# A change to a kernel

A Trainium2 kernel in raw Bass. Each change is traced through the code before it is run; then its result is given, and at the end why.

## The inputs

The reference program's inputs, by name, type and shape:

~~~text
x: float32 [1250, 1024]
src: int32 [41250]
dst: int32 [41250]
edge_weight: float32 [41250]
L0_gnn_bias: float32 [1024]
L0_mix_W_qkv: float32 [1024, 3072]
L0_mix_qn_w: float32 [1024]
L0_mix_kn_w: float32 [1024]
L0_mix_W_out: float32 [1024, 1024]
L0_mix_b_out: float32 [1024]
L0_ffn_norm_scale: float32 [1024]
L0_ffn_gate_w: float32 [1024, 8]
L0_ffn_gate_b: float32 [8]
L0_ffn_mlp1_w: float32 [8, 1024, 512]
L0_ffn_mlp1_b: float32 [8, 512]
L0_ffn_mlp2_w: float32 [8, 256, 1024]
L0_ffn_mlp2_b: float32 [8, 1024]
~~~

## The kernel

This version passes the check below. Parts that the changes do not touch are left out, as marked.

~~~python
from contextlib import ExitStack
import concourse.bass as bass
from concourse import mybir
F32 = mybir.dt.float32
F16 = mybir.dt.float16
I32 = mybir.dt.int32
U32 = mybir.dt.uint32
ALU = mybir.AluOpType
ACT = mybir.ActivationFunctionType
AX = mybir.AxisListType
ENG = mybir.EngineType
P = 128
N, D = 1250, 1024
TT = 125
NT = N // TT
KT = D // P
# ... lines 17 to 19 left out
E, HID = 8, 256
# ... lines 21 to 29 left out
STEPS = (GROUPS + 2) * G
# ... lines 31 to 43 left out
BLOCKS = (2 * N + E * (P - 1)) // P
SX = 32.0
SW = 256.0
ST = 16.0
# ... lines 48 to 52 left out
A_AT = 40000
# ... lines 54 to 57 left out
def build_gps_layer(nc, x, edges, gnn_bias, w_qkv, qn_w, kn_w, w_flat, b_out,
# ... lines 59 to 63 left out
    with ExitStack() as ctx:
        arena = ctx.enter_context(nc.sbuf_tensor("arena", [P, TOP // 4], F32))
        bank = [ctx.enter_context(nc.psum_tensor(f"bank{b}", [P, 512], F32)) for b in range(6)]
        windows = ctx.enter_context(nc.psum_tensor("windows", [P, G * P], F32))
        bank += [windows[:, 0:512], windows[:, 512:1024]]
        sem = lambda name: ctx.enter_context(nc.semaphore(name))
# ... lines 70 to 84 left out
        class Place:
            def __init__(self, at, end):
                self.at, self.end = at, end
            def __call__(self, shape, dt=F32):
                n = 2 if dt == F16 else 4
                for s in shape:
                    n *= s
                v = view(self.at, shape, dt)
                self.at += -(-n // 32) * 32
                assert self.at <= self.end, (self.at, self.end)
                return v
        S = Place(S_AT, TOP)
        ident = S([P])
        ones = S([P])
        upper = S([P])
# ... lines 100 to 140 left out
        w_first = C([3]); w_last = C([3]); ends_i = C([3, 2], I32); n_win = C([3]); first = C([3])
        past = C([3]); shift = C([3])
        pick = C([3, STEPS], F16)
        step_iota = C([STEPS])
        win_pick = C([3, STEPS], F16)
        win_f = C([STEPS])
        wsc = C([STEPS])
        B = Place(B_AT, C_AT)
        part = [B([2, HALF], F16) for _ in range(2)]
        wide = [view(one_hot_at, [PIECE]), view(stage_at, [PIECE]), view(B_AT, [PIECE]), view(xs_late_at, [PIECE])]
        knw = B([D])
        kw = B([512])
        kt_ = [B([D], F16) for _ in range(2)]
        vt_ = [B([PAIRS, 130], F16) for _ in range(2)]
        junk = B([512], F16)
        xs = [B([D]) for _ in range(2)] + xs_late
        B.at = B_AT + 2 * PIECE * 4
        acc_lo_part += [B([8 * P], F16) for _ in range(2)]
        wo = view(B_AT, [2, KT, D], F16)
        acc_hi_part = view(table_at, [WINDOWS // 8, 8 * P], F16)
        T = Place(table_at, TOP)
        xm = [T([D]) for _ in range(2)]
        tm = [T([D]) for _ in range(2)]
        xn2 = T([D])
        tt = T([KT, TT])
        logits = T([NT, E]); top_v = T([NT, E]); top_i = T([NT, E], U32)
        quarter.append(T([QUARTER]))
        quarter_part.append(T([2, QUARTER], F16))
        after_quarter = T.at
        bias_b = T([D]); scale_b = T([D])
        gate_f = T([KT * E])
        gate_bias = T([E])
        Q = Place(stage_at, after_quarter)
        usq = [Q([GW]) for _ in range(2)]
        qss = Q([3, GW])
        wg = view(C_AT, [2, KT, D], F16)
        slot_off = [B_AT, XNT_AT, A_AT + 40000]
        eslot = [(view(o, [2, KT * 512], F16), view(o + 16384, [2, 2 * D], F16)) for o in slot_off]
        arena16 = arena[:, :].bitcast(F16)
        C = Place(C_AT, S_AT)
        bias = C([3 * BIAS])
        T = C
        hb = T([2 * HID]); glu = T([HID]); lin = T([HID]); sg = T([HID]); act = T([HID])
        actT = T([2, 2, P], F16)
        blk_i = T([BLOCKS], I32); bias_i = T([BLOCKS], I32); exp_i = T([BLOCKS], I32); base_i = T([E + 1], I32)
        T2 = Place(table_at, TOP)
        rows = [T2([D]) for _ in range(2)]
        row_idx = [T2([1], I32) for _ in range(2)]
# ... lines 189 to 208 stand in the diff
        xt_psum = sem("xt_psum"); xt_hi = sem("xt_hi"); xt_done = sem("xt_done")
        wide_in = [sem(f"wide_in{b}") for b in range(4)]
        wkv_hi = sem("wkv_hi"); wkv_lo = sem("wkv_lo")
        stage_in = [sem(f"stage_in{h}") for h in range(2)]
# ... lines 213 to 223 left out
        qk_ready = sem("qk_ready"); q_sq = sem("q_sq"); m_mm = sem("m_mm"); m_hi = sem("m_hi"); m_done = sem("m_done")
# ... lines 225 to 232 left out
        xb_ready = sem("xb_ready"); mix_mm = sem("mix_mm"); x1_half = sem("x1_half")
        xn2_ready = sem("xn2_ready"); base_ready = sem("base_ready")
        base_out = [sem(f"base_out{h}") for h in range(2)]
        sd2_ready = sem("sd2_ready"); stat2_ready = sem("stat2_ready")
        t_ready = sem("t_ready")
# ... lines 238 to 244 stand in the diff
        row_in = [sem(f"row_in{h}") for h in range(2)]; idx_ready = sem("idx_ready")
        rt_psum = sem("rt_psum"); rt_hi = sem("rt_hi"); rt_done = sem("rt_done")
        h_mm = sem("h_mm"); h_evac = sem("h_evac"); glu_ready = sem("glu_ready"); sg_ready = sem("sg_ready")
        act_ready = sem("act_ready"); at_psum = sem("at_psum"); a_hi = sem("a_hi"); a_done = sem("a_done")
        y_mm = sem("y_mm"); y_ready = sem("y_ready")
        y_scaled = sem("y_scaled"); y_added = sem("y_added"); to_ready = sem("to_ready")
        probs_ready = sem("probs_ready"); prob_mm = sem("prob_mm"); p_ready = sem("p_ready")
# ... lines 252 to 254 left out
        START = 1
        class Steps:
            def __init__(self, eng, s):
                self.eng, self.s, self.base, self.n = eng, s, 0, 0
            def done(self, ins):
                self.n += 1
                ins.then_inc(self.s, 1)
                self.eng.wait_ge(self.s, self.base + self.n)
            def enter(self, i, per):
                self.start = self.base + self.n if not hasattr(self, "start") else self.start
                self.base, self.n, self.per = self.start + i * per, 0, per
            def leave(self, iters):
                assert self.n == self.per, (self.n, self.per)
                self.base, self.n = self.start + iters * self.per, 0
# ... lines 269 to 271 left out
        def tok(i, n=TT):
            return bass.ds(i * TT, n)
# ... lines 274 to 291 left out
        Q_AT = {}
        for u in range(11):
            if u in (1, 3, 5, 7, 9, 10):
                Q_AT[u, "mid"] = KV_GROUPS + len(Q_AT)
# ... lines 296 to 301 stand in the diff
            for a, b in ((0, 112), (112, TT)):
                eng.dma_start(to[a:b], frm[a:b]).then_inc(s, 16)
        def row_of(rows3, i):
            return rows3[bass.ds(i, 1)].rearrange("o p d -> (o p) d")
# ... lines 306 to 320 left out
        def _(sp):
# ... lines 322 to 325 left out
            def load_wkv(m):
# ... lines 327 to 329 left out
                sp.dma_start(wide_part(m), kv_rows[:, 4 * below:4 * below + 4, D + q * 512:D + (q + 1) * 512]).then_inc(wide_in[m % 4], 16)
# ... lines 331 to 356 left out
            def load_wq(t, h):
                if t > 0:
                    sp.wait_ge(q_mm, 6 * t + 3 * h - 3)
                for hl in range(2):
                    sp.dma_start(wq[h][:, hl].rearrange("p k c -> p (k c)"), split_dram[hl, t, :, h * D:(h + 1) * D]).then_inc(wq_in[h], 16)
            def load_wo(hl):
                for m in range(N_PIECE_O):
                    sp.dma_start(wo[:, hl, 2 * m:2 * m + 2, :], split_dram[hl, N_PIECE_Q + m].rearrange("p (k c) -> p k c", c=D)).then_inc(wo_in[hl], 16)
            def load_wg():
                for half in range(2):
                    for hl in range(2):
                        sp.dma_start(wg[:, hl, :, half * 512:half * 512 + 512],
                                     wg_dram[hl].rearrange("(k p c) -> p k c", p=P, c=D)[:, :, half * 512:half * 512 + 512]).then_inc(wg_in[half], 16)
# ... lines 370 to 406 left out
            sp.dma_start(gate_f, gate_w).then_inc(mixc_in, 16)
            sp.dma_start(gate_bias, gate_b.partition_broadcast(P)).then_inc(mixc_in, 16)
# ... lines 409 to 449 left out
            def load_bias(e, s):
                at = e % 3 * BIAS
                sp.dma_start(bias[:, at:at + 2 * HID], mlp1_b[e * 2 * HID:(e + 1) * 2 * HID].partition_broadcast(P)).then_inc(s, 16)
                sp.dma_start(bias[:, at + 2 * HID:at + BIAS], mlp2_b[e * D:(e + 1) * D].partition_broadcast(P)).then_inc(s, 16)
            sp.wait_ge(mix_mm, 2 * NT)
# ... lines 455 to 462 left out
            sp.wait_ge(spare_in, 16)
            for h in range(2):
                sp.wait_ge(quarter_out[h], 16 * QUARTERS)
            sp.sem_inc(t_whole, 1)
# ... lines 467 to 472 stand in the diff
                sp.sem_inc(expert_ready, 1)
            sp.wait_ge(count_in, 1)
            for e in range(3, E):
                done = sp.value_load(base_i[0:1, e - 2:e - 1], min_val=1, max_val=BLOCKS)
                sp.wait_ge(y_ready, START + done)
# ... lines 478 to 483 left out
        def _(pool):
            st = Steps(pool, pool_step)
            for s in (at_done,):
                pool.sem_inc(s, START)
            st.done(pool.memset(ident, 0.0))
            pool.affine_select(out=ident, in_=ident, pattern=[[-1, P]], compare_op=ALU.not_equal, fill=1.0,
                               base=0, channel_multiplier=1).then_inc(consts, 1)
            pool.memset(ones, 1.0).then_inc(consts, 1)
            st.done(pool.memset(upper, 1.0))
            pool.affine_select(out=upper, in_=upper, pattern=[[1, P]], compare_op=ALU.is_gt, fill=0.0,
                               base=0, channel_multiplier=-1).then_inc(consts, 1)
            pool.iota(step_iota, [[1, STEPS]], base=0, channel_multiplier=0,
                      allow_small_or_imprecise_dtypes=True).then_inc(consts, 1)
            pool.iota(col_iota, [[1, P], [0, 2]], base=0, channel_multiplier=0,
                      allow_small_or_imprecise_dtypes=True).then_inc(consts, 1)
            pool.memset(zeros, 0.0).then_inc(consts, 1)
            for tile_, v in ((eps_x, EPS_LN / (SX * SX)), (eps_k, EPS_Q * 65536.0), (eps_den, 64e-12 * EPS_Q),
                             (eps_b, EPS_LN), (eps_t, EPS_T / (ST * ST))):
                pool.memset(tile_, v).then_inc(consts, 1)
# ... lines 503 to 505 left out
            pool.wait_ge(kv_used, START + NT)
# ... lines 507 to 511 left out
            def attend_lo(j, g, unit):
                pool.wait_ge(at_hi, unit + 1)
                pool.tensor_tensor(ut16[:, j, bass.ds(2 * g + 1, 1), :].rearrange("p o n -> p (o n)"), att[j % 2],
                                   ut16[:, j, bass.ds(2 * g, 1), :].rearrange("p o n -> p (o n)"), ALU.subtract).then_inc(at_done, 1)
# ... lines 516 to 518 left out
            pool.tensor_tensor(bias_b, bias_b, tm[1], ALU.add).then_inc(mixc_ready, 1)
            pool.wait_ge(mixc_ready, 1)
            def mix_in(i, h, t):
                pool.wait_ge(xm_in[h], 32 * (t + 1))
                pool.tensor_tensor(xm[h][0:TT], xm[h][0:TT], bias_b[0:TT], ALU.add).then_inc(xb_ready, 1)
            def mix_out(i, h):
                pool.wait_ge(t_ready, i + 1)
                pool.tensor_tensor(xm[h][0:TT], xm[h][0:TT], xn2[0:TT], ALU.add).then_inc(base_ready, 1)
# ... lines 527 to 536 left out
            for t in range(1, NT // 2 - 1):
                for h in range(2):
                    i = 2 * t + h
                    attend_lo(4 * h, t + 1, PAIRS * (t + 1) + 4 * h)
                    mix_out(i - 1, 1 - h)
# ... lines 542 to 554 stand in the diff
                for c, at in enumerate(([o // 2 for o in slot_off], [0, BIAS, 2 * BIAS])):
                    pool.memset(moves[:, c, e:e + 1], float(at[(e + 1) % 3] - at[e % 3])).then_inc(route_iota, 1)
            pool.wait_ge(tokens_ready, 1)
            pool.wait_ge(t_whole, 1)
            def gather(b, s):
                pool.tensor_copy(row_idx[s], tok_of[:, bass.ds(b, 1)]).then_inc(idx_ready, 1)
                pool.wait_ge(idx_ready, b + 1)
                apart(pool)
                pool.indirect_dma_start(out=rows[s], out_offset=None, in_=t_dram,
                                        in_offset=bass.IndirectOffsetOnAxis(ap=row_idx[s], axis=0)).then_inc(row_in[s], 16)
            def add_block(b, s):
                pool.tensor_copy(to_idx[s], to_of[:, bass.ds(b, 1)]).then_inc(to_ready, 1)
# ... lines 567 to 571 left out
                pool.indirect_dma_start(out=out, out_offset=bass.IndirectOffsetOnAxis(ap=to_idx[s], axis=0), in_=ysb[s], in_offset=None,
                                        compute_op=ALU.add).then_inc(y_added, 16)
# ... lines 574 to 590 left out
        def _(pe):
            for s in (kv_used, gate_mm):
                pe.sem_inc(s, START)
            pe.wait_ge(consts, 11)
            rows_of = [P, P, LAST_ROWS]
            def first_counts():
                pe.wait_ge(table_step, 1)
                for r in range(3):
                    for q in range(r):
                        pe.matmul(bank[7][:, r:r + 1], ones[0:rows_of[q], :], n_win[0:rows_of[q], q:q + 1], start=(q == 0), stop=False)
                    mm = pe.matmul(bank[7][:, r:r + 1], upper[0:rows_of[r], :], n_win[0:rows_of[r], r:r + 1], start=(r == 0), stop=True)
                mm.then_inc(table_mm, 1)
            def table_column(c, b):
                terms = ((dst8, src_hi), (lo_c,), (ew_hi, ew_lo), (None,))[c]
                for r in range(3):
                    n = rows_of[r]
                    for term in terms:
                        lhs, rhs = (ones16[0:n, :], win_pick) if c == 3 else (term[0:n, r, :], pick)
                        mm = pe.matmul(bank[b][:, 0:STEPS], lhs, rhs[0:n, r, :], start=(r == 0 and term is terms[0]), stop=(r == 2 and term is terms[-1]))
                mm.then_inc(table_mm, 1)
            def xt_half(i, half):
                o = bank[xt_bank(i, half)]
                for k in range(4):
                    mm = pe.transpose(o[:, k * TT:(k + 1) * TT], xs[i % 4][0:TT, (4 * half + k) * P:(4 * half + k + 1) * P], ident[0:TT, 0:TT])
                mm.then_inc(xt_psum, 1)
            def kv_unit(i, b, c0, lower=None):
                for k in range(KT):
# ... lines 618 to 621 left out
                    for n, (l, r) in enumerate(((0, 0), (0, 1), (1, 0))):
                        mm = pe.matmul(bank[b][0:TT, :], xt[:, l, k, tok(i)], wkv[:, r, k, c0:c0 + 512],
                                       start=(k == 0 and n == 0), stop=(k == KT - 1 and n == 2))
                mm.then_inc(kv_mm, 1)
            def kv_sums():
                for p in range(PAIRS):
                    for l, r in ((0, 0), (0, 1), (1, 0)):
                        mm = pe.matmul(bank[3 + p // 3][:, (p % 3) * 130:(p % 3) * 130 + 129], kt_[l][0:TT, p * P:(p + 1) * P],
                                       vt_[r][0:TT, p, 0:129], start=False, stop=False, skip_group_check=True)
                mm.then_inc(kv_used, 1)
            def step_slots(n):
                _, slot = nc.values_load_multi_w_load_instructions(
# ... lines 634 to 636 left out
            def steps(n, zero_with=None, slot=None):
# ... lines 638 to 647 left out
                for j in range(G):
# ... lines 649 to 651 left out
                    mm = pe.matmul(o, key_lo, lo, start=False, stop=False, skip_group_check=True)
# ... lines 653 to 717 left out
            def kv_turn():
                pe.wait_ge(kvn_ready, 1)
                for p in range(PAIRS):
                    mm = pe.transpose(bank[3 + p // 4][:, (p % 4) * P:(p % 4 + 1) * P], kvn[:, p, :], ident)
                mm.then_inc(kvt_psum, 1)
            def wo_fold(n):
# ... lines 724 to 730 left out
                for c, (l, r) in enumerate(((0, 0), (0, 1), (1, 0))):
                    mm = pe.matmul(bank[fold_bank(n)][:, :], kvt[:, l, k * P:(k + 1) * P], wo[:, r, k, half * 512:half * 512 + 512], start=(c == 0), stop=(c == 2))
# ... lines 733 to 743 left out
            def q_units(t, first=False, last=False):
                for u in range(6):
# ... lines 746 to 750 left out
                    for k in range(KT):
# ... lines 752 to 755 left out
                        for c, (l, r) in enumerate(((0, 0), (1, 0), (0, 1))):
                            mm = pe.matmul(bank[u % 3][:, 0:n], wq[h][:, l, k, :], xt[:, r, k, a:a + n],
                                           start=(k == 0 and c == 0), stop=(k == KT - 1 and c == 2))
                    mm.then_inc(q_mm, 1)
# ... lines 760 to 782 left out
            def attend_part(t, h, o, half, a, b):
                c0 = half * 512
                for k in range(a, b):
                    for c, (l, r) in enumerate(((0, 0), (0, 1), (1, 0))):
                        mm = pe.matmul(o[half][0:TT, :], ut16[:, k, bass.ds(2 * t + l, 1), h * TT:(h + 1) * TT].rearrange("p o n -> p (o n)"),
                                       wo[:, r, k, c0:c0 + 512], start=False, stop=(k == KT - 1 and c == 2))
                if b == KT:
                    mm.then_inc(mix_mm, 1)
            pe.wait_ge(acc_done, START + GROUPS)
            pe.wait_ge(wg_in[0], 32)
            pe.wait_ge(q_evac, START + 3 * KT)
# ... lines 794 to 800 left out
            pe.wait_ge(at_f, START + 4)
# ... lines 802 to 807 left out
            pe.wait_ge(at_done, START + PAIRS)
# ... lines 809 to 811 left out
            def mix_tile(i, h, t, attend=True):
# ... lines 813 to 817 left out
                if h == 0:
                    pe.wait_ge(at_done, START + PAIRS * (t + 1))
# ... lines 820 to 824 left out
            def gate_tile(i, h):
                pe.wait_ge(t_ready, i + 1)
                if not (isinstance(i, int) and i == 0):
                    pe.wait_ge(tt_done, 2 * i)
                for k in range(KT):
                    mm = pe.transpose(bank[4 + k // 4][:, (k % 4) * TT:(k % 4 + 1) * TT], tm[h][0:TT, k * P:(k + 1) * P], ident[0:TT, 0:TT])
# ... lines 831 to 852 stand in the diff
            mm.then_inc(token_mm, 1)
            pe.wait_ge(probs_ready, 1)
            for u in range(2 * NT):
                for c in range(2):
                    mm = pe.matmul(bank[1][:, 0:BLOCKS], place_hot[0:TT, u, :], block_p[0:TT, c, u, :], start=(u == 0 and c == 0), stop=(u == 2 * NT - 1 and c == 1))
            mm.then_inc(prob_mm, 1)
            def row_T(b, s, q):
                pe.wait_ge(row_in[s], 16 * (q + 1))
                for k in range(KT):
                    mm = pe.transpose(bank[2 + 2 * s + k // 4][:, (k % 4) * P:(k % 4 + 1) * P], rows[s][:, k * P:(k + 1) * P], ident)
                mm.then_inc(rt_psum, 1)
            def up(b, s, off, half):
# ... lines 865 to 867 left out
                for k in range(4 * half, 4 * half + 4):
                    for c, (l, r) in enumerate(((0, 0), (0, 1), (1, 0))):
                        mm = pe.matmul(bank[6][:, :], rowT[s][:, l, k, :], arena16[:, bass.ds(off + (r * KT + k) * 512, 512)],
                                       start=(k == 0 and c == 0), stop=(k == KT - 1 and c == 2))
                if half == 1:
                    mm.then_inc(h_mm, 1)
            def act_T(b):
                pe.wait_ge(act_ready, b + 1)
                for k in range(2):
                    mm = pe.transpose(bank[7][:, k * P:(k + 1) * P], act[:, k * P:(k + 1) * P], ident)
                mm.then_inc(at_psum, 1)
            def down(b):
                off = pe.value_load(blk_i[0:1, bass.ds(b, 1)], min_val=0, max_val=TOP // 2 - 12288)
                pe.wait_ge(a_done, b + 1)
                pe.wait_ge(y_ready, START + b)
                for half in range(2):
                    for k in range(2):
                        for c, (l, r) in enumerate(((0, 0), (0, 1), (1, 0))):
                            mm = pe.matmul(bank[half][:, :], actT[:, l, k, :], arena16[:, bass.ds(off + 8192 + r * 2048 + k * D + half * 512, 512)],
                                           start=(k == 0 and c == 0), stop=(k == 1 and c == 2))
                mm.then_inc(y_mm, 1)
            def expert_block(b, s, q, first=False, last=False):
                off = pe.value_load(blk_i[0:1, bass.ds(b, 1)], min_val=0, max_val=TOP // 2 - 12288)
                need = pe.value_load(exp_i[0:1, bass.ds(b, 1)], min_val=0, max_val=E)
# ... lines 892 to 911 left out
        def _(act_e):
            a_ = act_e
            st = Steps(a_, act_step)
            for s in (q_evac,):
                a_.sem_inc(s, START)
# ... lines 917 to 924 left out
            def row_sums(i):
# ... lines 926 to 929 left out
                a_.activation(st_[:, 1:2], st_[:, 0:1], ACT.Copy, scale=-1.0 / D).then_inc(row_mean, 1)
# ... lines 931 to 1187 left out
        def _(v):
# ... lines 1189 to 1214 left out
            def window_picks():
# ... lines 1216 to 1219 left out
                for r in range(3):
                    st.done(v.tensor_scalar(pick[:, r, :], step_iota, first[:, r:r + 1], None, ALU.is_ge))
                    st.done(v.scalar_tensor_tensor(pick[:, r, :], step_iota, past[:, r:r + 1], pick[:, r, :], ALU.is_lt, ALU.mult))
                    ins = v.scalar_tensor_tensor(win_pick[:, r, :], step_iota, shift[:, r:r + 1], pick[:, r, :], ALU.add, ALU.mult)
# ... lines 1224 to 1278 left out
            def accumulate(n):
                s = n % 2
                _, at = nc.values_load_multi_w_load_instructions(
# ... lines 1282 to 1396 left out
            def key_sums():
                v.wait_ge(kv_used, START + NT)
                for b in range(3):
                    n = min(3, PAIRS - 3 * b)
                    ins = v.tensor_scalar(ks_sum[:, 3 * b:3 * b + n], bank[3 + b][:, 0:390].rearrange("p (a b) -> p a b", b=130)[:, 0:n, P], 2.0 ** -12, 1e-30,
# ... lines 1402 to 1407 left out
                for b in range(3):
                    n = min(3, PAIRS - 3 * b)
                    for r0 in (0, 64):
                        ins = v.tensor_tensor(kvn[r0:r0 + 64, 3 * b:3 * b + n, r0:r0 + 64],
# ... lines 1412 to 1414 left out
            def kvt_lo():
                for b in range(2):
                    c = slice(4 * b * P, 4 * (b + 1) * P)
                    v.wait_ge(kvt_hi, b + 1)
                    ins = v.tensor_tensor(kvt[:, 1, c], bank[3 + b][:, :], kvt[:, 0, c], ALU.subtract)
                ins.then_inc(kvt_ready, 1)
            def fold_lo(n):
# ... lines 1422 to 1424 left out
                v.scalar_tensor_tensor(wo[:, 1, k, c], bank[fold_bank(n)][:, :], FOLD, wo[:, 0, k, c], ALU.mult, ALU.subtract).then_inc(m_done, 1)
            def acc_part_lo(k):
                v.wait_ge(acc_hi, k + 1)
                v.tensor_tensor(acc_lo_part[k], w_acc[:, k * D:(k + 1) * D], acc_hi_part[:, k, :], ALU.subtract).then_inc(acc_lo, 1)
            def q_unit(t, u):
# ... lines 1430 to 1432 left out
                v.wait_ge(q_split, START + 6 * t + u)
                v.tensor_tensor(qss[:, g, 0:n], qss[:, g, 0:n], usq[u % 2][:, 0:n], ALU.add).then_inc(q_split, 1)
            def attend_unit(j, g, unit):
# ... lines 1436 to 1440 left out
                if unit >= 2:
                    v.wait_ge(at_done, START + unit - 1)
                st.done(v.tensor_tensor(a, o[:, 0:AW], eps_row[:, cols], ALU.add))
# ... lines 1444 to 1470 left out
            def add_half(i, h, half):
# ... lines 1472 to 1474 left out
                v.wait_ge(mix_mm, 2 * i + half + 1)
                v.scalar_tensor_tensor(xm[h][0:TT, c], o[0:TT, :], 1.0 / (SX * SW), xm[h][0:TT, c], ALU.mult, ALU.add).then_inc(x1_half, 1)
            def mix_norm(i, t, h):
# ... lines 1478 to 1486 left out
                v.tensor_scalar(xn2[0:TT], xm[h][0:TT], ln_mv[0:TT, h, 0:1], ln_rs[0:TT, h, :], ALU.subtract, ALU.mult).then_inc(xn2_ready, 1)
                v.wait_ge(sd2_ready, 2 * i + 2)
                st.done(v.reciprocal(tiny[0:TT, 2:3], tiny[0:TT, 1:2]))
                v.wait_ge(t_out[h], 32 * t)
                v.wait_ge(xn2_ready, i + 1)
# ... lines 1492 to 1499 stand in the diff
            for j in range(2):
                attend_unit(j, 1, PAIRS + j)
            for half in range(2):
# ... lines 1503 to 1510 left out
            for i in range(2, NT - 2):
                t, h = divmod(i, 2)
                unit = PAIRS * (t + 1) + 4 * h
                qs = list(quarters(i))
                attend_unit(4 * h, t + 1, unit)
# ... lines 1516 to 1521 stand in the diff
                attend_unit(4 * h + 2, t + 1, unit + 2)
                quarter_split(qs[2])
                add_half(i, h, 0)
                attend_unit(4 * h + 3, t + 1, unit + 3)
                quarter_split(qs[3])
                add_half(i, h, 1)
                for q in qs[4:]:
                    quarter_split(q)
# ... lines 1530 to 1537 stand in the diff
                add_half(i, i % 2, 1)
                for q in quarters(i, 4):
# ... lines 1540 to 1608 stand in the diff
            st.done(v.tensor_tensor(prob[0:TT, 1, :], pe_[0:TT], prob[0:TT, 0, :], ALU.mult))
            st.done(v.tensor_copy(p_hl[0:TT, 0, :], flat(prob[0:TT])))
            st.done(v.tensor_tensor(p_hl[0:TT, 1, :], flat(prob[0:TT]), p_hl[0:TT, 0, :], ALU.subtract))
            for c in range(2):
                ins = v.tensor_tensor(block_p[0:TT, c], block_hot[0:TT], p_hl[0:TT, c, :].unsqueeze(2).to_broadcast([TT, 2 * NT, BLOCKS]), ALU.mult)
            ins.then_inc(probs_ready, 1)
            v.wait_ge(prob_mm, 1)
            st.done(v.tensor_copy(p_of, bank[1][:, 0:BLOCKS]))
            v.sem_inc(p_ready, 1)
            def row_lo(b, s):
                for q in range(2):
                    v.wait_ge(rt_hi, 2 * b + q + 1)
                    ins = v.tensor_tensor(rowT[s][:, 1, 4 * q:4 * q + 4, :], bank[2 + 2 * s + q][:, :].rearrange("p (k n) -> p k n", n=P),
                                          rowT[s][:, 0, 4 * q:4 * q + 4, :], ALU.subtract)
                ins.then_inc(rt_done, 1)
            def swiglu(b):
                at = v.value_load(bias_i[0:1, bass.ds(b, 1)], min_val=0, max_val=2 * BIAS)
                v.wait_ge(h_mm, b + 1)
                v.scalar_tensor_tensor(hb, bank[6][:, :], 1.0 / (ST * SW), bias[:, bass.ds(at, 2 * HID)], ALU.mult, ALU.add).then_inc(h_evac, 1)
# ... lines 1628 to 1631 left out
                st.done(v.scalar_tensor_tensor(lin, lin, 1.0, glu, ALU.add, ALU.mult))
# ... lines 1633 to 1635 left out
            def act_lo(b):
                v.wait_ge(a_hi, b + 1)
                v.tensor_tensor(actT[:, 1, :, :], bank[7][:, 0:2 * P].rearrange("p (k n) -> p k n", n=P), actT[:, 0, :, :], ALU.subtract).then_inc(a_done, 1)
            def evac_y(b, s):
                at = v.value_load(bias_i[0:1, bass.ds(b, 1)], min_val=0, max_val=2 * BIAS)
# ... lines 1641 to 1643 left out
                for half in range(2):
                    ins = v.scalar_tensor_tensor(ysb[s][:, half * 512:half * 512 + 512], bank[half][:, :], 1.0 / (SX * SW),
                                                 bias[:, bass.ds(at + 2 * HID + half * 512, 512)], ALU.mult, ALU.add)
                ins.then_inc(y_ready, 1)
# ... lines 1648 to 1708 left out
~~~

## The check

Each version is built for the chip and then run in the instruction-level simulator with its race detector on. The run must end, and the outputs must be finite and agree with the reference within bounds. A version can fail by a data race, a semaphore race, a deadlock, NaN or inf, wrong values, a read of memory that it has not written, or a refusal by the build. The simulator fills memory that was never written with NaN and refuses most reads of bytes that still belong to an earlier tile.

## Change 1, to the kernel above

~~~diff
--- before.py
+++ after.py
@@ -189,20 +189,21 @@
         rowT = [T2([2, KT, P], F16) for _ in range(2)]
         ysb = [T2([D]) for _ in range(2)]
         to_idx = [T2([1], I32) for _ in range(2)]
+        W = Place(A_AT + 40000, A_AT + 40000 + 8 * D)
+        e_iota = W([NT, E]); idx_f = W([NT, E]); oh = [W([NT, E]) for _ in range(2)]; both = W([NT, E]); run = W([NT + 1, E])
+        slot_f = W([2, NT]); slot_i = W([2, NT], I32); slot_p = W([2, 2, NT], I32); slot_pf = W([2, 2, NT])
+        place_iota = W([P]); place_hot = W([2 * NT, P], F16)
         R = Place(24576, A_AT)
-        oh = [R([NT, E]) for _ in range(2)]
-        both = R([NT, E]); rank = R([NT, E]); tot = R([NT, E]); pre = R([NT, E])
-        cnt = R([E]); cnt_i = R([E], I32); nblk = R([E]); cum = R([E + 1])
+        cnt_i = R([E], I32); nblk = R([E]); cum = R([E + 1]); steps_of = R([E + 1, E]); upto = R([E + 1, E]); cum_of = R([2 * NT]); cum_hot = [R([NT, E]) for _ in range(2)]; block_f = R([2 * NT])
         ge = R([BLOCKS, E - 1]); moved = R([BLOCKS, E - 1]); moves = R([2, E - 1])
-        e_iota = R([NT, E]); b_iota = R([BLOCKS]); expf = R([BLOCKS]); expf2 = R([BLOCKS]); offf = R([2, BLOCKS])
-        slot_f = R([2 * NT]); slot_i = R([2 * NT], I32); tok_of = R([BLOCKS], I32)
+        b_iota = R([BLOCKS]); expf = R([BLOCKS]); expf2 = R([BLOCKS]); offf = R([2, BLOCKS])
+        tok_of = R([BLOCKS], I32)
         to_of = R([BLOCKS], I32); p_of = R([BLOCKS]); tok_f = R([BLOCKS]); empty = R([BLOCKS]); spare_row = R([1])
-        slot_p = R([2, 2 * NT], I32); slot_pf = R([2, 2 * NT])
-        place_iota = R([P]); token_f = R([NT])
-        place_hot = R([2 * NT, P], F16); block_token = R([2 * NT, BLOCKS], F16); block_hot = R([2 * NT, BLOCKS])
+        token_f = R([NT])
+        block_token = R([2 * NT, BLOCKS], F16); block_hot = R([2 * NT, BLOCKS])
         R2 = Place(A_AT, A_AT + 40000)
         block_p = R2([2, 2 * NT, BLOCKS], F16); p_hl = R2([2, 2 * NT], F16)
-        prob = R([2, NT]); pe_ = R([NT]); pden = R([NT]); idx_f = R([NT, E])
+        prob = R([2, NT]); pe_ = R([NT]); pden = R([NT])
         passed = sem("passed"); table_in = sem("table_in"); consts = sem("consts")
         x_in = [sem(f"x_in{b}") for b in range(4)]
         xn_first = sem("xn_first"); xn_ready = sem("xn_ready"); row_sum = sem("row_sum"); row_mean = sem("row_mean"); row_sq = sem("row_sq"); row_var = sem("row_var"); row_sd = sem("row_sd"); row_rs = sem("row_rs"); stat_ready = sem("stat_ready"); sd_ready = sem("sd_ready")
@@ -238,7 +239,7 @@
         t_out = [sem(f"t_out{h}") for h in range(2)]
         tt_psum = sem("tt_psum"); tt_done = sem("tt_done")
         gate_mm = sem("gate_mm"); gate_done = sem("gate_done")
-        route_iota = sem("route_iota"); route_mm = sem("route_mm")
+        route_iota = sem("route_iota"); rank_iota = sem("rank_iota"); rank_mm = sem("rank_mm"); route_mm = sem("route_mm")
         count_in = sem("count_in"); route_exp = sem("route_exp"); pexp_in = sem("pexp_in")
         slots_ready = sem("slots_ready"); token_mm = sem("token_mm"); tokens_ready = sem("tokens_ready")
         w_slot_in = sem("w_slot_in"); expert_ready = sem("expert_ready")
@@ -296,6 +297,7 @@
             Q_AT[u, "end"] = KV_GROUPS + len(Q_AT)
         assert len(Q_AT) == Q_GROUPS
         FIRST_SPLIT = 11
+        FIRST_RANKS = NT - 3
         def splits(unit):
             return range(max(3 * (unit - FIRST_SPLIT), 0), min(3 * (unit - FIRST_SPLIT) + 3, KT))
         def tile_dma(eng, to, frm, s):
@@ -467,6 +469,8 @@
             sp.wait_ge(gate_done, START + NT)
             sp.wait_ge(row_in[1], 16)
             for e in (1, 2):
+                if e == 2:
+                    sp.wait_ge(prob_mm, 1)
                 load_expert(e, w_slot_in)
                 load_bias(e, w_slot_in)
                 sp.wait_ge(w_slot_in, 128 * (e + 1))
@@ -542,13 +546,15 @@
                     for j in range(4 * h + 1, 4 * h + 4):
                         attend_lo(j, t + 1, PAIRS * (t + 1) + j)
                     mix_in(i + 1, 1 - h, (i + 1) // 2)
+            pool.wait_ge(m_mm, 2 * KT)
+            pool.iota(e_iota, [[0, NT], [1, E]], base=0, channel_multiplier=0, allow_small_or_imprecise_dtypes=True).then_inc(rank_iota, 1)
+            pool.iota(place_iota, [[1, P]], base=0, channel_multiplier=0, allow_small_or_imprecise_dtypes=True).then_inc(rank_iota, 1)
             mix_out(NT - 3, 1)
             mix_out(NT - 2, 0)
             mix_in(NT - 1, 1, NT // 2 - 1)
             mix_out(NT - 1, 1)
             pool.wait_ge(mix_mm, 2 * NT)
-            for tile_, pattern, mult in ((e_iota, [[0, NT], [1, E]], 0), (b_iota, [[1, BLOCKS]], 0),
-                                         (place_iota, [[1, P]], 0), (token_f, [[TT, NT]], 1), (spare_row, [[1, 1]], 1)):
+            for tile_, pattern, mult in ((b_iota, [[1, BLOCKS]], 0), (token_f, [[TT, NT]], 1), (spare_row, [[1, 1]], 1)):
                 pool.iota(tile_, pattern, base=1 if tile_ is token_f else N + 1 if tile_ is spare_row else 0, channel_multiplier=mult,
                           allow_small_or_imprecise_dtypes=True).then_inc(route_iota, 1)
             for e in range(E - 1):
@@ -831,22 +837,28 @@
                 mm.then_inc(tt_psum, 1)
             def gate_logits(i):
                 pe.wait_ge(tt_done, 2 * (i + 1))
-                pe.wait_ge(gate_done, START + i)
+                pe.wait_ge(gate_done, START + max(i - 1, 0))
                 for k in range(KT):
-                    mm = pe.matmul(bank[6][0:TT, 0:E], tt[:, k, :], gate_f[:, k * E:(k + 1) * E], start=(k == 0), stop=(k == KT - 1))
+                    mm = pe.matmul(bank[6][0:TT, i % 2 * E:i % 2 * E + E], tt[:, k, :], gate_f[:, k * E:(k + 1) * E], start=(k == 0), stop=(k == KT - 1))
                 mm.then_inc(gate_mm, 1)
+            def ranks(a, b):
+                o, flat = bank[7][0:TT, a * E:b * E], lambda v: v[0:TT, a:b].rearrange("p a b -> p (a b)")
+                pe.matmul(o, upper[0:TT, 0:TT], flat(both), start=True, stop=False)
+                return pe.matmul(o, ones[0:TT, 0:TT], flat(run), start=False, stop=True)
             gate_tile(0, 0)
             pe.wait_ge(mixc_in, 80)
             for i in range(2, NT):
                 mix_tile(i, i % 2, i // 2, attend=i < NT - 2)
                 gate_logits(i - 2)
                 gate_tile(i - 1, 1 - i % 2)
+            pe.wait_ge(route_mm, 1)
+            ranks(0, FIRST_RANKS).then_inc(rank_mm, 1)
             gate_logits(NT - 2)
             gate_tile(NT - 1, 1)
             gate_logits(NT - 1)
-            pe.wait_ge(route_mm, 1)
-            pe.matmul(bank[0][0:TT, 0:NT * E], upper[0:TT, 0:TT], both[0:TT].rearrange("p a b -> p (a b)"), start=True, stop=True)
-            pe.matmul(bank[1][:, 0:NT * E], ones[0:TT, :], both[0:TT].rearrange("p a b -> p (a b)"), start=True, stop=True).then_inc(route_mm, 1)
+            pe.wait_ge(route_mm, 2)
+            pe.matmul(bank[1][:, 0:E], ones[0:TT, :], run[0:TT, NT, :], start=True, stop=True).then_inc(rank_mm, 1)
+            ranks(FIRST_RANKS, NT).then_inc(rank_mm, 1)
             pe.wait_ge(slots_ready, 1)
             for u in range(2 * NT):
                 mm = pe.matmul(bank[4][:, 0:BLOCKS], place_hot[0:TT, u, :], block_token[0:TT, u, :], start=(u == 0), stop=(u == 2 * NT - 1))
@@ -1492,8 +1504,43 @@
                 v.scalar_tensor_tensor(tm[h][0:TT], xn2[0:TT], tiny[0:TT, 2:3], scale_b[0:TT], ALU.mult, ALU.mult).then_inc(t_ready, 1)
             def gate(i):
                 v.wait_ge(gate_mm, START + i + 1)
-                v.scalar_tensor_tensor(logits[0:TT, bass.ds(i, 1), :].rearrange("p a b -> p (a b)"), bank[6][0:TT, 0:E], 1.0 / ST, gate_bias[0:TT],
+                v.scalar_tensor_tensor(logits[0:TT, i, :], bank[6][0:TT, i % 2 * E:i % 2 * E + E], 1.0 / ST, gate_bias[0:TT],
                                        ALU.mult, ALU.add).then_inc(gate_done, 1)
+            def top_two(a, b):
+                v.wait_ge(gate_done, START + b)
+                for i in range(a, b):
+                    ins = v.max(top_v[0:TT, i, :], logits[0:TT, i, :])
+                st.done(ins)
+                for i in range(a, b):
+                    ins = v.max_index(top_i[0:TT, i, :], top_v[0:TT, i, :], logits[0:TT, i, :])
+                st.done(ins)
+            def choices(a, b):
+                st.done(v.tensor_copy(idx_f[0:TT, a:b], top_i[0:TT, a:b]))
+                for c in range(2):
+                    ins = v.tensor_tensor(oh[c][0:TT, a:b], e_iota[0:TT, a:b], idx_f[0:TT, a:b, c:c + 1].to_broadcast([TT, b - a, E]), ALU.is_equal)
+                st.done(ins)
+                ins = v.tensor_tensor(both[0:TT, a:b], oh[0][0:TT, a:b], oh[1][0:TT, a:b], ALU.add)
+                for i in range(a, b):
+                    st.done(ins)
+                    ins = v.tensor_tensor(run[0:TT, i + 1, :], run[0:TT, i, :], both[0:TT, i, :], ALU.add)
+                ins.then_inc(route_mm, 1)
+            def places(a, b):
+                for c in range(2):
+                    ins = v.tensor_tensor(cum_hot[c][0:TT, a:b], oh[c][0:TT, a:b], bank[7][0:TT, a * E:b * E].rearrange("p (a b) -> p a b", b=E), ALU.mult)
+                st.done(ins)
+                for c in range(2):
+                    ins = v.tensor_reduce(slot_f[0:TT, c, a:b], cum_hot[c][0:TT, a:b], AX.X, ALU.add)
+                st.done(ins)
+                st.done(v.tensor_copy(slot_i[0:TT, :, a:b], slot_f[0:TT, :, a:b]))
+                v.tensor_scalar(slot_p[0:TT, 0, :, a:b], slot_i[0:TT, :, a:b], P - 1, None, ALU.bitwise_and)
+                st.done(v.tensor_scalar(slot_p[0:TT, 1, :, a:b], slot_i[0:TT, :, a:b], 7, None, ALU.logical_shift_right))
+                for q in range(2):
+                    ins = v.tensor_copy(slot_pf[0:TT, q, :, a:b], slot_p[0:TT, q, :, a:b])
+                st.done(ins)
+                for c in range(2):
+                    ins = v.tensor_tensor(place_hot[0:TT, c * NT + a:c * NT + b], place_iota[0:TT].unsqueeze(1).to_broadcast([TT, b - a, P]),
+                                          slot_pf[0:TT, 0, c, a:b].unsqueeze(2).to_broadcast([TT, b - a, P]), ALU.is_equal)
+                return ins
             def quarter_split(q):
                 v.wait_ge(quarter_hi, q + 1)
                 v.scalar_tensor_tensor(quarter_part[q % 2][:, 1, :], quarter[q % 2], SW, quarter_part[q % 2][:, 0, :], ALU.mult, ALU.subtract).then_inc(quarter_lo, 1)
@@ -1516,6 +1563,7 @@
                 mix_norm(i - 1, (i - 1) // 2, 1 - h)
                 if i > 2:
                     gate(i - 3)
+                    top_two(i - 3, i - 2)
                 quarter_split(qs[0])
                 attend_unit(4 * h + 1, t + 1, unit + 1)
                 quarter_split(qs[1])
@@ -1530,8 +1578,13 @@
             for i in range(NT - 2, NT):
                 mix_norm(i - 1, (i - 1) // 2, 1 - i % 2)
                 gate(i - 3)
+                top_two(i - 3, i - 2)
                 for q in quarters(i, 0, 3):
                     quarter_split(q)
+                if i == NT - 1:
+                    v.wait_ge(rank_iota, 2)
+                    st.done(v.memset(run[:, 0, :], 0.0))
+                    choices(0, FIRST_RANKS)
                 add_half(i, i % 2, 0)
                 for q in quarters(i, 3, 4):
                     quarter_split(q)
@@ -1540,69 +1593,56 @@
                     quarter_split(q)
             mix_norm(NT - 1, NT // 2 - 1, 1)
             gate(NT - 3)
+            v.wait_ge(rank_mm, 1)
+            v.wait_ge(mix_mm, 2 * NT)
+            places(0, FIRST_RANKS)
             gate(NT - 2)
+            top_two(NT - 3, NT - 1)
+            v.wait_ge(route_iota, 3 + 2 * (E - 1))
+            v.memset(cum[:, 0:1], 0.0)
+            st.done(v.tensor_tensor(upto, b_iota[:, 0:E + 1].unsqueeze(2).to_broadcast([P, E + 1, E]), e_iota[:, 0:1, :].to_broadcast([P, E + 1, E]), ALU.is_gt))
             gate(NT - 1)
-            v.wait_ge(gate_done, START + NT)
-            v.wait_ge(route_iota, 5 + 2 * (E - 1))
-            for i in range(NT):
-                ins = v.max(top_v[0:TT, i, :], logits[0:TT, i, :])
+            top_two(NT - 1, NT)
+            choices(FIRST_RANKS, NT)
+            v.tensor_tensor(pe_[0:TT], top_v[0:TT, :, 1], top_v[0:TT, :, 0], ALU.subtract).then_inc(route_exp, 1)
+            v.wait_ge(rank_mm, 2)
+            st.done(v.tensor_scalar(cnt_i, bank[1][:, 0:E], float(P - 1), None, ALU.add))
+            st.done(v.tensor_scalar(cnt_i, cnt_i, 7, None, ALU.logical_shift_right))
+            st.done(v.tensor_scalar(nblk, cnt_i, 1.0, None, ALU.max))
+            st.done(v.tensor_tensor(steps_of, upto, nblk.unsqueeze(1).to_broadcast([P, E + 1, E]), ALU.mult))
+            st.done(v.tensor_reduce(cum, steps_of, AX.X, ALU.add))
+            v.wait_ge(rank_mm, 3)
+            places(FIRST_RANKS, NT)
+            for c in range(2):
+                ins = v.tensor_tensor(cum_hot[c][0:TT], oh[c][0:TT], cum[0:TT, 0:E].unsqueeze(1).to_broadcast([TT, NT, E]), ALU.mult)
             st.done(ins)
-            for i in range(NT):
-                ins = v.max_index(top_i[0:TT, i, :], top_v[0:TT, i, :], logits[0:TT, i, :])
+            for c in range(2):
+                ins = v.tensor_reduce(cum_of[0:TT, c * NT:(c + 1) * NT], cum_hot[c][0:TT], AX.X, ALU.add)
             st.done(ins)
-            v.tensor_tensor(pe_[0:TT], top_v[0:TT, :, 1], top_v[0:TT, :, 0], ALU.subtract).then_inc(route_exp, 1)
-            st.done(v.tensor_copy(flat(idx_f[0:TT]), flat(top_i[0:TT])))
+            st.done(v.tensor_tensor(block_f[0:TT], cum_of[0:TT], slot_pf[0:TT, 1].rearrange("p a b -> p (a b)"), ALU.add))
+            st.done(v.tensor_tensor(block_hot[0:TT], b_iota[0:TT].unsqueeze(1).to_broadcast([TT, 2 * NT, BLOCKS]),
+                                    block_f[0:TT].unsqueeze(2).to_broadcast([TT, 2 * NT, BLOCKS]), ALU.is_equal))
             for c in range(2):
-                ins = v.tensor_tensor(oh[c][0:TT], e_iota[0:TT], idx_f[0:TT, :, c:c + 1].to_broadcast([TT, NT, E]), ALU.is_equal)
-            st.done(ins)
-            v.tensor_tensor(flat(both[0:TT]), flat(oh[0][0:TT]), flat(oh[1][0:TT]), ALU.add).then_inc(route_mm, 1)
-            v.wait_ge(route_mm, 2)
-            v.memset(pre[:, 0, :], 0.0)
-            st.done(v.tensor_copy(flat(tot), bank[1][:, 0:NT * E]))
-            for i in range(1, NT):
-                st.done(v.tensor_tensor(pre[:, i, :], pre[:, i - 1, :], tot[:, i - 1, :], ALU.add))
-            st.done(v.tensor_tensor(cnt, pre[:, NT - 1, :], tot[:, NT - 1, :], ALU.add))
-            st.done(v.tensor_scalar(cnt_i, cnt, float(P - 1), None, ALU.add))
-            st.done(v.tensor_scalar(cnt_i, cnt_i, 7, None, ALU.logical_shift_right))
-            v.memset(cum[:, 0:1], 0.0)
-            st.done(v.tensor_scalar(nblk, cnt_i, 1.0, None, ALU.max))
-            for e in range(E):
-                st.done(v.tensor_tensor(cum[:, e + 1:e + 2], cum[:, e:e + 1], nblk[:, e:e + 1], ALU.add))
+                ins = v.tensor_tensor(block_token[0:TT, c * NT:(c + 1) * NT], block_hot[0:TT, c * NT:(c + 1) * NT],
+                                      token_f[0:TT].unsqueeze(2).to_broadcast([TT, NT, BLOCKS]), ALU.mult)
+            ins.then_inc(slots_ready, 1)
             v.tensor_copy(base_i, cum)
             v.memset(offf[:, 1, :], 0.0)
             v.memset(offf[:, 0, :], float(slot_off[0] // 2))
             st.done(v.tensor_tensor(ge, b_iota.unsqueeze(2).to_broadcast([P, BLOCKS, E - 1]),
                                     cum[:, 1:E].unsqueeze(1).to_broadcast([P, BLOCKS, E - 1]), ALU.is_ge))
             st.done(v.tensor_reduce(expf, ge, AX.X, ALU.add))
+            v.wait_ge(token_mm, 1)
+            v.tensor_scalar(tok_of, bank[4][:, 0:BLOCKS], -1.0, 0.0, ALU.add, ALU.max).then_inc(tokens_ready, 1)
+            st.done(v.tensor_copy(tok_f, bank[4][:, 0:BLOCKS]))
+            st.done(v.tensor_scalar(empty, tok_f, 0.5, spare_row, ALU.is_lt, ALU.mult))
+            v.scalar_tensor_tensor(to_of, tok_f, -1.0, empty, ALU.add, ALU.add)
             for c, to in enumerate((blk_i, bias_i)):
                 st.done(v.tensor_tensor(moved, ge, moves[:, c:c + 1, :].to_broadcast([P, BLOCKS, E - 1]), ALU.mult))
                 st.done(v.tensor_reduce(expf2, moved, AX.X, ALU.add))
                 v.tensor_tensor(to, expf2, offf[:, c, :], ALU.add)
             st.done(v.tensor_copy(exp_i, expf))
             v.sem_inc(count_in, 1)
-            st.done(v.tensor_tensor(flat(rank[0:TT]), bank[0][0:TT, 0:NT * E], flat(pre[0:TT]), ALU.add))
-            st.done(v.scalar_tensor_tensor(rank[0:TT], cum[0:TT, 0:E].unsqueeze(1).to_broadcast([TT, NT, E]), float(P), rank[0:TT], ALU.mult, ALU.add))
-            for c in range(2):
-                st.done(v.tensor_tensor(flat(oh[c][0:TT]), flat(oh[c][0:TT]), flat(rank[0:TT]), ALU.mult))
-                ins = v.tensor_reduce(slot_f[0:TT, c * NT:(c + 1) * NT], oh[c][0:TT], AX.X, ALU.add)
-            st.done(ins)
-            st.done(v.tensor_copy(slot_i[0:TT], slot_f[0:TT]))
-            v.tensor_scalar(slot_p[0:TT, 0, :], slot_i[0:TT], P - 1, None, ALU.bitwise_and)
-            st.done(v.tensor_scalar(slot_p[0:TT, 1, :], slot_i[0:TT], 7, None, ALU.logical_shift_right))
-            st.done(v.tensor_copy(flat(slot_pf[0:TT]), flat(slot_p[0:TT])))
-            v.tensor_tensor(place_hot[0:TT], place_iota[0:TT].unsqueeze(1).to_broadcast([TT, 2 * NT, P]),
-                            slot_pf[0:TT, 0, :].unsqueeze(2).to_broadcast([TT, 2 * NT, P]), ALU.is_equal)
-            st.done(v.tensor_tensor(block_hot[0:TT], b_iota[0:TT].unsqueeze(1).to_broadcast([TT, 2 * NT, BLOCKS]),
-                                    slot_pf[0:TT, 1, :].unsqueeze(2).to_broadcast([TT, 2 * NT, BLOCKS]), ALU.is_equal))
-            for c in range(2):
-                ins = v.tensor_tensor(block_token[0:TT, c * NT:(c + 1) * NT], block_hot[0:TT, c * NT:(c + 1) * NT],
-                                      token_f[0:TT].unsqueeze(2).to_broadcast([TT, NT, BLOCKS]), ALU.mult)
-            ins.then_inc(slots_ready, 1)
-            v.wait_ge(token_mm, 1)
-            v.tensor_scalar(tok_of, bank[4][:, 0:BLOCKS], -1.0, 0.0, ALU.add, ALU.max).then_inc(tokens_ready, 1)
-            st.done(v.tensor_copy(tok_f, bank[4][:, 0:BLOCKS]))
-            st.done(v.tensor_scalar(empty, tok_f, 0.5, spare_row, ALU.is_lt, ALU.mult))
-            v.scalar_tensor_tensor(to_of, tok_f, -1.0, empty, ALU.add, ALU.add)
             v.wait_ge(pexp_in, 1)
             st.done(v.tensor_scalar(pden[0:TT], pe_[0:TT], 1.0, None, ALU.add))
             st.done(v.reciprocal(prob[0:TT, 0, :], pden[0:TT]))
~~~

### Trace

1. The diff in order.
- Buffers: a new place `W` at `A_AT + 40000` (8*D = 8192 bytes) holds `e_iota`, `idx_f`, `oh`, `both`, `run`, the slot tiles, `place_iota` and `place_hot`. `R` loses those except `run`, which is new, loses `rank`, `tot`, `pre` and `cnt` as well, and gains `steps_of`, `upto`, `cum_of`, `cum_hot`, `block_f`.
- Semaphores: `rank_iota`, `rank_mm`. Constant: `FIRST_RANKS = 7`.
- sp: expert 2 waits for `prob_mm`.
- pool: two iotas move up behind `m_mm >= 2*KT`; `route_iota` loses two counts.
- pe: gate logits alternate columns 0:8 and 8:16 of bank 6, with the wait loosened; `ranks` writes bank 7; the count goes to bank 1.
- vector: `top_two`, `choices` and `places` run piecewise; block starts come from a masked reduce; the order of the tail changes.

2. Space in `W`, within 5 KiB of its limit, so in bytes. `e_iota` 320, `idx_f` 320, `oh` 640, `both` 320, `run` 11*8*4 = 352: 1952. `slot_f` 80 padded to 96, `slot_i` 96, `slot_p` 160, `slot_pf` 160: 2464. `place_iota` 512: 2976. `place_hot` 20*128*2 = 5120: 8096. The end is 8192, so the assertion holds. `R` has 15424 bytes and uses about 8000 with BLOCKS = 27.

3. Who else owns the `W` bytes? They are the head of `slot_off[2]`. Expert 2's load comes after `sp.wait_ge(prob_mm, 1)`; the prob matmuls are the last readers of `place_hot`, and the vector readers of the other tiles precede `probs_ready`. On the early side, pool waits for `m_mm` at 2*KT, and the vector engine waits for `rank_iota` 2 before `memset(run[:, 0, :])` and `choices`. The earlier owner's declaration is left out. The new wait on the fold matmuls suggests fold operands, but that cannot be confirmed from print.

4. Can the `prob_mm` wait close a cycle? `prob_mm` needs `probs_ready`, which needs `slots_ready`, `token_mm` and `pexp_in`. None of the printed waits on that path needs `expert_ready`. Expert 1 is still loaded first with its count at 256. No cycle appears.

5. Counts. `route_iota`: 3 iotas plus 2*(E-1) = 14 memsets, 17, as waited for. `route_mm`: the two calls of `choices` give 1 and 2; pe waits for 1, then 2. `rank_mm`: pe gives 1 after `ranks(0, 7)`, 2 after the count, 3 after `ranks(7, 10)`; vector waits for 1, 2, 3 in that order. Each has one incrementing engine.

6. Arithmetic. `run[i]` is the sum of `both` over tiles before i, per partition. `upper` gives the count within a tile and `ones` sums `run` over partitions, so bank 7 holds the expert-local rank. `slot_p` takes rank & 127 and rank >> 7; `block_f = cum + (rank >> 7)` equals the old `(128*cum + rank) >> 7`. `upto[j, e]` is j > e, so `cum[j]` sums `nblk` below j, and `cum[0]` is 0. The values agree with the old chain. Each DVE step has at most one PSUM operand, which is legal.

7. `R` bytes before the mix ends. `places(0, 7)` writes `cum_hot` in `R` only after `v.wait_ge(mix_mm, 2 * NT)`; `upto` and `b_iota` come after `route_iota`, whose pool increments follow the same mix wait. Nothing in `R` is touched early on the printed lines.

8. Bank 7. `ranks(0, 7)` writes columns 0:56, read by `places(0, 7)` after `rank_mm` 1. `ranks(7, 10)` writes columns 56:80 after `route_mm` 2, given by `choices(7, 10)`, which stands on the vector queue behind `places(0, 7)`, whose reads of bank 7 were waited for by `st.done`. So the second write is behind the first read. Bank 1: the count is written after `route_mm` 2 and read after `rank_mm` 2, and the prob matmuls come after `probs_ready`. Both banks are ordered.

9. Bank 6. pe: `pe.wait_ge(gate_done, START + max(i - 1, 0))`, then eight matmuls into `bank[6][0:TT, i % 2 * E:i % 2 * E + E]`. Vector: `v.wait_ge(gate_mm, START + i + 1)`, then a read of the same bank at `i % 2 * E`. For i = 0 the wait is START; for i = 1 it is START too, so no `gate` need have finished; for i = 8 it is START + 7, meaning gates 0 to 6. The columns differ, so `gate(i - 1)` keeps its bytes. Is the bank kept apart? The former wait `START + i` required `gate(i - 1)` to have finished; the new one does not.

10. Does another wait order `gate(7)`'s read against `gate_logits(8)`? The latter's waits: `tt_done` 18, which needs tile 8's transposes, hence `t_ready` 9 from `mix_norm(8)`; `route_mm` 1 ahead of `ranks`; and `gate_done` START + 7. On vector, trip i = 9 does `mix_norm(8)`, `gate(6)`, `top_two(6, 7)`, `choices(0, 7)` (giving `route_mm` 1), both `add_half` calls, then `mix_norm(9)`, then `gate(7)`. Every one of pe's three conditions is met by work before `gate(7)`. In the other direction `gate(7)` waits for `gate_mm` START + 8, given by `gate_logits(7)`; it does not wait for `gate_logits(8)`. So pe may write columns 0:8 of bank 6 while vector reads columns 8:16.

11. The last pair repeats it: `gate_logits(9)` waits for START + 8, so `gate(7)` is done. `gate(8)` waits for START + 9, which `gate_logits(8)` gives. The read by `gate(8)`, behind `places(0, 7)`, is unordered with `gate_logits(9)`'s writes: tile 9's `t_ready` comes from `mix_norm(9)`, ahead of `gate(7)`. For middle tiles the unseen waits of `mix_tile` could supply an order, but the tail has no `mix_tile` between.

12. Is disjointness of columns enough? The Trainium skill's page "PSUM — Partial Sum Buffer" says that a TensorE write and a VectorE read on one bank and quadrant at the same time collide even at disjoint columns, and that guarding must be by bank and quadrant rather than address. Both accesses cover partitions 0 to 124 of bank 6, so all four quadrants are shared. The `start` of `gate_logits(8)` clears only bits, so the data of gate 7 stays; values are not the trouble.

13. Remaining places: `top_two` waits for the vector engine's own `gate_done`; slices a:b are disjoint between calls. `place_hot`'s last write precedes waited vector work before `slots_ready`, as the strict FIFO of that engine carries it. Nothing further turns up.

14. Weighing: space, counts and arithmetic hold. The loosened `gate_done` wait leaves a PE write and a vector read of bank 6 with no order in the tail. A detector that tracks PSUM by bank should report it; one that tracks only bytes would let it through. The forecast is a data race of the bank-conflict kind.

Verdict before the run: it fails with a data race (chance of passing: 30 in 100).

### Result

The version failed with a data race.

~~~text
PsumBankConflict: PSUM bank conflict (core 0): PE WRITE(windows) and the earlier DVE READ(windows) both use PSUM bank 6, partitions 0-31, and nothing orders them: the earlier instruction is DVE instruction #809 and engine PE is only synchronized with DVE instructions through #799.
Prior Instruction I-12194 : DVE TensorScalarPtr wait:S[gate_mm]>=7 out=[dt.float32@arena_set+49640:[[53200, 125], [1, 8]]] in=[dt.float32@windows_set+8:[[1024, 125], [1, 8]], 0.0625, dt.float32@arena_set+52976:[[53200, 125], [1, 8]]] op0=AluOpType.mult reverse0=False op1=AluOpType.add reverse1=False apply_transpose=False is_tensor_scalar_addr=False is_scalar_tensor_tensor=True is_tensor_tensor_scan=False negate_second_output=False  update:S[gate_done]++1
Current Instruction I-7609 :  PE Matmult wait:S[gate_done]>=6 out=[dt.float32@windows_set:[[1024, 125], [1, 8]]] in=[dt.float32@arena_set+52912:[[53200, 128], [1, 8]], dt.float32@arena_set+48600:[[53200, 128], [1, 125]]] start_tensor_calc=True stop_tensor_calc=False tile_size=(128, 128) tile_position=(0, 0) 
~~~

## Trying a fix

Step 9 found it. DVE #809, waiting for `gate_mm` 7, is `gate(5)`; PE, waiting for `gate_done` 6, is `gate_logits(6)`, and PE is synchronized only through #799. With both tiles' logits kept in bank 6, the repair must order each gate read of that bank before the next tile's write, in loop and tail alike.

~~~diff
--- before.py
+++ after.py
@@ -838,5 +838,5 @@
             def gate_logits(i):
                 pe.wait_ge(tt_done, 2 * (i + 1))
-                pe.wait_ge(gate_done, START + max(i - 1, 0))
+                pe.wait_ge(gate_done, START + i)
                 for k in range(KT):
                     mm = pe.matmul(bank[6][0:TT, i % 2 * E:i % 2 * E + E], tt[:, k, :], gate_f[:, k * E:(k + 1) * E], start=(k == 0), stop=(k == KT - 1))
~~~

`START + i` makes `gate_logits(i)` wait for `gate(i - 1)`, which itself needs only `gate_logits(i - 1)`, so every bank 6 pair is ordered. In the tail `gate(8)` stands behind `places(0, 7)`, whose `rank_mm` 1 comes before `gate_logits(8)` on PE; no cycle appears. The remaining risk is a hidden fault later on, chiefly the unseen earlier owner of the `W` bytes or earlier users of bank 7. Chance of passing: 77 in 100.

The patched version passed the check.

The pass confirms that `START + i` closes the reported pair; the patched version was not run on a chip. It cures the fault at all tiles. The forecast's "itself needs only `gate_logits(i - 1)`" is too narrow: `gate(8)` also stands behind the `rank_mm` and `mix_mm` waits before `places(0, 7)`. Given up is the overlap of one tile's logits with the previous tile's read; the alternating columns stay but protect nothing.

## Why change 1 failed

Ordering goes by bank and quadrant, and disjoint columns do not help; the rule is in the message and on the Trainium skill's page "PSUM — Partial Sum Buffer". The passing kernel waited with `START + i`, which covers the previous tile's read.

On a chip an overlap would raise `PSUM_COLLISION`, and the page reports that colliding reads mostly return wrong data; not run.

The trace in hindsight. The forecast before the first run was right: steps 9 and 12 decide the case, step 9 with the loosened wait and step 12 with the bank rule. The pairs of steps 10 and 11 are in the tail, later than the reported one.

Step 12 has one false remark, "values are not the trouble". The bits-only clear is correct, but the same skill page says that a read colliding with a TensorE write mostly returns wrong data.

Step 11 left open whether "the unseen waits of `mix_tile` could supply an order" for middle tiles. The message settles that for one: `mix_tile(8)` stands just ahead of `gate_logits(6)`, and nothing orders the pair. The tail pairs of steps 10 and 11 stay likely, not reported.

Step 14's doubt is settled as well: the checker goes by bank. Step 3's earlier owner rests on left-out lines; the patched version passed with the `W` bytes where they are, which reports no fault there but does not name the owner.

To carry over. When a wait on a PSUM reader is loosened by one trip because the output now alternates, check that it alternates between banks or between quadrants, or that another wait orders the two accesses. Alternating columns on the same partitions of one bank leaves the PE write and the VectorE or ScalarE read in the same bank and quadrants.
